# A change to a kernel

A Trainium2 kernel in raw Bass. Each change is traced through the code before it is run; then its result is given, and at the end why.

## The kernel

This version passes the check below. Parts that the changes do not touch are left out, as marked.

~~~python
import math
from contextlib import ExitStack
import concourse.bass as bass
from concourse import mybir
F32 = mybir.dt.float32
F32R = mybir.dt.float32r
BF16 = mybir.dt.bfloat16
ALU = mybir.AluOpType
ACT = mybir.ActivationFunctionType
AX = mybir.AxisListType
NB = 4
TOK = 256
CH = 2048
NI = 128
SC = 1.0 / float(128.0 ** 0.5)
BIG = -3.0e38
class Sems(dict):
    def __init__(self, nc, stack):
        super().__init__()
        self.nc, self.stack = nc, stack
    def __missing__(self, name):
        self[name] = self.stack.enter_context(self.nc.semaphore("s_" + name))
# ... lines 23 to 26 left out
    def wait_ge(self, sem, value):
        if value > self.made.get(sem.name, 0):
            self.engine.wait_ge(sem, value)
            self.made[sem.name] = value
def f32(ap):
    return ap.bitcast(F32)
# ... lines 33 to 53 left out
ROWS = {n: i for i, n in enumerate(("bo0", "bo1", "b2_0", "vb1", "ob1", "b2_1", "vb2", "ob2", "b2_2",
                                    "vb3", "ob3", "gamma", "beta"))}
NROW = len(ROWS)
QSCALE = {18: 0.25, 21: 1.0 / 16.0, 24: 8.0 ** -0.5}
SLOT = {**{c: c % 8 for c in range(16)}, 16: 0, 17: 1, 18: 2, 19: 3, 20: 4, 21: 5, 22: 6, 23: 7, 24: 5}
PIECES = [("c", 0, d) for d in range(2)]
PIECES += [("w", c, SLOT[c], j) for c in range(8) for j in range(4)]
PIECES += [("c", 1, d) for d in range(2)]
# ... lines 62 to 67 stand in the diff
    return PIECE_AT["c", half, 1] + 1
def pieces_at(t, place):
    if t <= 14:
        k = 7 + 2 * t + place
        return [k] if k < 36 else []
    if 55 <= t <= 70:
        return [36 + 2 * (t - 55) + place]
# ... lines 75 to 80 stand in the diff
    return pe.matmul(o, wl, xh, start=False, stop=last, skip_group_check=skip)
def ln_stats(dve, w, S, tag, k, src, scr, rms=False):
    st, mv, rs = scr["st"], scr["mv"], scr["rs"]
    dve.bn_stats(st[:, 0, :], src[:, 0, :])
    dve.bn_stats(st[:, 1, :], src[:, 1, :]).then_inc(S[tag + "_stats"])
# ... lines 86 to 88 left out
    if rms:
        w.wait_ge(S[tag + "_moments"], k + 1)
        dve.tensor_tensor(rs[:, 0:2], mv[:, :, 0], mv[:, :, 0], ALU.mult).then_inc(S[tag + "_square"])
        w.wait_ge(S[tag + "_square"], k - 19)
        dve.tensor_tensor(mv[:, :, 1], mv[:, :, 1], rs[:, 0:2], ALU.add).then_inc(S[tag + "_power"])
def ln_rsqrt(pool, w, S, tag, k, scr, eps, neghalf, rms=False):
# ... lines 95 to 100 left out
    pool.tensor_scalar(rs[:, 2:4], mv[:, :, 1], eps, None, ALU.add).then_inc(S[tag + "_eps"])
    w.wait_ge(S[tag + "_eps"], k + 1)
    pool.tensor_tensor(rs[:, 4:6], rs[:, 2:4], neghalf, ALU.pow).then_inc(S[tag + "_rsqrt"])
def ln_norm(dve, w, S, tag, k, src, scr, rms=False):
    mv, rs, xn = scr["mv"], scr["rs"], scr["xn"]
# ... lines 106 to 122 left out
class Memory:
    def __init__(self, nc, top):
        lo = -(-nc.sbuf_base // 32) * 32 + 32
# ... lines 126 to 130 left out
        for k, (lo, hi) in enumerate(self.free):
# ... lines 132 to 140 left out
        for lo, hi in sorted([p for p in self.free if p[1] > p[0]] + list(places)):
# ... lines 142 to 146 left out
class Tiles:
    def __init__(self, memory):
        self.memory, self.places = memory, []
    def __call__(self, name, shape, dt=F32):
        tile, place = self.memory.take(name, shape, dt)
        self.places.append(place)
        return tile
    def close(self):
        self.memory.give(self.places)
        self.places = []
class Common:
    def __init__(self, nc, top, dram):
        self.nc, self.dram = nc, dram
        self.S = Sems(nc, top)
        self.pe, self.act, self.dve, self.pool, self.sp = nc.tensor, nc.scalar, nc.vector, nc.gpsimd, nc.sync
        self.pe_w, self.act_w, self.dve_w = Waits(nc.tensor), Waits(nc.scalar), Waits(nc.vector)
        self.pool_w, self.sp_w = Waits(nc.gpsimd), Waits(nc.sync)
        self.memory = Memory(nc, top)
        self.W, self.slot = {}, {}
# ... lines 166 to 171 left out
    def give_slots(self, names):
        for n in names:
            self.slot[n].close()
    def give_part(self, n, columns):
        (lo, hi), = self.slot[n].places
        a, b, d, e = (lo + 4 * x for x in columns)
        self.memory.give([(a, b), (d, e)])
        self.slot[n].places = [(b, d), (e, hi)]
    def col(self, name, i, j=0, n=1):
        at = COLS[name, i][0] + j
# ... lines 182 to 188 stand in the diff
        src = c.dram["wts"][p[1]][:, 512 * p[3]:512 * p[3] + 512]
    c.sp.dma_start(c.stage[:, r, :], src).then_inc(S[f"ld_piece{r}"], 16)
def piece_parts(c, k):
    p = PIECES[k]
    src = c.stage[:, k % 4, :]
    if p[0] == "c":
        cc = slice(512 * p[1], 512 * p[1] + 512)
        return src, c.CTh[:, p[2], cc], c.CTl[:, p[2], cc], 1.0
    _, chunk, slot, j = p
    scale = (SC if chunk < 16 else QSCALE.get(chunk, 1.0)) if j == 0 else 1.0
    w = c.W[slot]
    return src, w[:, 512 * j:512 * j + 512], w[:, CH + 512 * j:CH + 512 * j + 512], scale
def piece_act(c, k):
    S, w = c.S, c.act_w
    src, hi, lo, scale = piece_parts(c, k)
    w.wait_ge(S[f"ld_piece{k % 4}"], 16 * (k // 4 + 1))
# ... lines 205 to 214 stand in the diff
        c.act.activation(hi, src, ACT.Identity, scale=scale).then_inc(S["act_split"])
    else:
        c.act.copy(hi, src).then_inc(S["act_split"])
def piece_dve(c, k):
    S, w = c.S, c.dve_w
    src, hi, lo, scale = piece_parts(c, k)
    w.wait_ge(S["act_split"], k + 1)
    if scale != 1.0:
        c.dve.scalar_tensor_tensor(out=lo, in0=src, scalar=scale, in1=f32(hi), op0=ALU.mult,
# ... lines 224 to 229 stand in the diff
        self.n_src = n_src
        self.ln = (8, 16, 20)[m]
        self.F, self.A2 = c.B[1:3], [c.B[3:5], [c.B[0], c.B[5]]]
# ... lines 233 to 235 left out
        self.sb = sb = c.tiles()
# ... lines 237 to 252 left out
def mlp_turn(c, s, b):
    S, w = c.S, c.pe_w
    w.wait_ge(S["ln_xn"], s.ln + b + 1)
    w.wait_ge(S["ld_ident"], 16)
    if b in (1, 3):
        w.wait_ge(S["m_hf"], 4 * s.m + (b + 1) // 2)
    turn4(c.pe, s.M[b], s.scr(c, b)["xn"], c.ident).then_inc(S["m_hT"])
def mlp_high(c, s, b):
    c.act_w.wait_ge(c.S["m_hf"], 4 * s.m + b + 1)
    c.act.copy(s.tokens(c, b)[0], s.scr(c, b)["xn"][:]).then_inc(c.S["m_hhi"])
def mlp_rsqrt(c, s, b):
    ln_rsqrt(c.pool, c.pool_w, c.S, "ln", s.ln + b, s.scr(c, b), 1e-6 if s.rms else 1e-5, c.neghalf, s.rms)
def mlp_ahead_dve(c, s, b, x):
    S, dve, w, m, scr = c.S, c.dve, c.dve_w, s.m, s.scr(c, b)
    src = s.src[:, 2 * b:2 * b + 2, :]
# ... lines 268 to 272 left out
    elif x == "scale":
# ... lines 274 to 277 left out
                z = dve.tensor_scalar(scr["xn"][:, d, :], ps, c.col("m_s", m, d), None, ALU.mult)
            else:
                z = dve.tensor_scalar(scr["xn"][:, d, :], ps, c.col("m_s", m, d), c.col("m_o", m, d), ALU.mult,
                                      ALU.add)
        z.then_inc(S["m_hf"])
    elif x == "parts":
        h, l = s.tokens(c, b)
        w.wait_ge(S["m_hhi"], 4 * m + b + 1)
        dve.tensor_tensor(l, scr["xn"][:], f32(h), ALU.subtract).then_inc(S["m_hlo"])
def mlp_sp(c, s, prev, nxt):
    sp, w, S = c.sp, c.sp_w, c.S
    before_end(c, w, prev)
    sp.dma_start(s.b2[:], c.dram["rows"][s.row]).then_inc(S["ld_b2"], 16)
    if s.m:
        spread_done(c, w, s.m)
    for i in sorted(s.pieces):
        for k in s.pieces[i]:
            piece_sp(c, k)
# ... lines 296 to 298 left out
def mlp_pe(c, s, prev, nxt):
    S, pe, w, m = c.S, c.pe, c.pe_w, s.m
    ca, cb = 16 + {0: 0, 1: 3, 2: 6}[m], 16 + {0: 1, 1: 4, 2: 7}[m]
# ... lines 302 to 308 stand in the diff
                w.wait_ge(S["act_exp"], NI)
                w.wait_ge(S["dve_max"], 2 * NI)
            else:
# ... lines 312 to 314 left out
        for d in range(2):
            o = d * 1024 + f * 128
            h, l = s.moving(c, g, d)
            z = mm3(pe, s.F[i % 2][:], W[:, o:o + 128], W[:, CH + o:CH + o + 128], h, l, d == 0, d == 1)
        z.then_inc(S["m_f1"])
    def fc2(i):
# ... lines 321 to 327 stand in the diff
                w.wait_ge(S["dve_v"], NI // 2)
                if g == 1:
                    w.wait_ge(S["dve_x"], 8)
                    w.wait_ge(S["dve_pt"], NI)
# ... lines 332 to 342 left out
    for i in range(17):
# ... lines 344 to 350 left out
        for b, x in NORMS.get(i, ()):
            if x == "turn":
                if b == 2 and m == 0:
                    w.wait_ge(S["dve_ot"], NI)
# ... lines 355 to 359 left out
def mlp_act(c, s, prev, nxt):
    S, act, w, m = c.S, c.act, c.act_w, s.m
    def gelu(i):
# ... lines 363 to 365 left out
        act.activation(s.G[:, i % 2, :], s.F[i % 2][:], s.gelu, bias=c.col("m_b1", m, f)).then_inc(S["m_gelu"])
# ... lines 367 to 381 left out
    S, dve, w, m = c.S, c.dve, c.dve_w, s.m
# ... lines 383 to 414 left out
    S, pool, w, m = c.S, c.pool, c.pool_w, s.m
# ... lines 416 to 442 left out
def mlp_end(c, w, m):
    S = c.S
    w.wait_ge(S["m_f2"], 16 * m + 16)
    w.wait_ge(S["m_gelu"], 16 * m + 16)
    w.wait_ge(S["m_x"], 4 * m + 4)
    w.wait_ge(S["m_xb"], 4 * m + 4)
    if m:
# ... lines 450 to 458 stand in the diff
    return i // 64, (i // 16) % 4, i % 16
class Attn:
    def __init__(self, c, sb):
        self.QTh, self.QTl = sb("QTh", [128, 2, 256], F32R), sb("QTl", [128, 2, 256], F32R)
        self.KT = sb("KT", [128, 2, 2, 258], F32R)
        self.Vh, self.Vl = sb("Vh", [128, 2, 2, 256], F32R), sb("Vl", [128, 2, 2, 256], F32R)
        self.E = sb("E", [128, 3, 2, 258])
# ... lines 466 to 484 stand in the diff
    for k in range(4):
        piece_sp(c, k)
# ... lines 487 to 498 stand in the diff
        for _ in range(n):
            pe.matmul(s.QKB[:, 0:256], c.units[:, 0:128], c.units[:], start=True, stop=True)
    def turn_x(n):
# ... lines 502 to 517 stand in the diff
            at = d * 256 + o
            mm3(pe, s.QKB[:, 0:256], W[:, at:at + 128], W[:, CH + at:CH + at + 128],
                c.hTh[:, d, x], c.hTl[:, d, x], d == 0, d == 1)
        for d in range(2):
            at = 512 + d * 256 + o
            m = mm3(pe, s.QKB[:, 256:512], W[:, at:at + 128], W[:, CH + at:CH + at + 128],
                    c.CTh[:, d, b * 256:b * 256 + 256], c.CTl[:, d, b * 256:b * 256 + 256], d == 0, d == 1)
        m.then_inc(S["pe_qk"])
    def values(i):
# ... lines 527 to 533 stand in the diff
            t0, at = b * 256 + t * 128, 1024 + d * 256
            m = mm3(pe, s.VB[:, t * 256:t * 256 + 256], c.CTh[:, d, t0:t0 + 128], c.CTl[:, d, t0:t0 + 128],
                    W[:, at:at + 256], W[:, CH + at:CH + at + 256], d == 0, d == 1)
        if t == 1:
            m.then_inc(S["pe_v"])
# ... lines 539 to 547 left out
    def turn_p(i):
        w.wait_ge(S["pool_p"], i + 1)
# ... lines 550 to 555 left out
    def attend(i):
# ... lines 557 to 560 left out
        w.wait_ge(S["dve_ot"], i)
        for k in range(2):
            m = mm3(pe, s.OTB[:, 0:256], s.Vh[:, j, k, o:o + 128], s.Vl[:, j, k, o:o + 128],
                    s.PTh[:, k, :], s.PTl[:, k, :], k == 0, k == 1)
        m.then_inc(S["pe_o"])
    def project(i):
        a, b, h = dec(i)
# ... lines 568 to 607 stand in the diff
    warm(25)
    queries_keys(0)
    for t in range(NI + 4):
        if t < NI:
# ... lines 612 to 639 stand in the diff
    def tokens_high(n):
        w.wait_ge(S["dve_hf"], n + 1)
        w.wait_ge(S["pe_qk"], 16 * (n - 1))
        act.copy(c.hTh[:, :, (n % 2) * 256:(n % 2) * 256 + 256], s.scr["xn"][:]).then_inc(S["act_hhi"])
    def queries_keys(i):
        a, b, h = dec(i)
# ... lines 646 to 649 left out
        act.activation(s.QTh[:, j, :], s.QKB[:, 0:256], ACT.Identity, bias=s.bqs[:, a, h:h + 1])
        act.activation(s.KT[:, j, 0, 0:256], s.QKB[:, 256:512], ACT.Identity, bias=c.col("bk", a, h)
                       ).then_inc(S["act_qk"])
    def exps(i):
# ... lines 654 to 656 left out
        for t, bank in enumerate((s.S0, s.S1)):
            w.wait_ge(S["dve_max"], 2 * i + t + 1)
# ... lines 659 to 668 stand in the diff
        act.copy(s.PTh[:], s.PTB[:]).then_inc(S["act_pt"])
# ... lines 670 to 685 stand in the diff
    queries_keys(0)
    for k in range(4, 7):
        piece_act(c, k)
# ... lines 689 to 712 stand in the diff
                mlp_high(c, nxt, b)
def attn_dve(c, s, nxt):
    S, dve, w = c.S, c.dve, c.dve_w
    xn = s.scr["xn"]
# ... lines 717 to 724 left out
    def norm(n):
        w.wait_ge(S["dve_hlo"], n)
        ln_norm(dve, w, S, "ln", n, batch_x(n), s.scr)
    def scaled(n):
        a = n // 4
        w.wait_ge(S["pe_hT"], n + 1)
        w.wait_ge(S["ld_cols"], 16)
# ... lines 732 to 734 left out
        m.then_inc(S["dve_hf"])
    def tokens_low(n):
        w.wait_ge(S["act_hhi"], n + 1)
        x = slice((n % 2) * 256, (n % 2) * 256 + 256)
        dve.tensor_tensor(c.hTl[:, :, x], xn[:], f32(c.hTh[:, :, x]), ALU.subtract).then_inc(S["dve_hlo"])
# ... lines 740 to 746 left out
    def queries_keys(i):
        a, b, h = dec(i)
        j = i % 2
        w.wait_ge(S["act_qk"], i + 1)
        dve.scalar_tensor_tensor(out=s.QTl[:, j, :], in0=s.QKB[:, 0:256], scalar=s.bqs[:, a, h:h + 1],
                                 in1=f32(s.QTh[:, j, :]), op0=ALU.add, op1=ALU.subtract)
# ... lines 753 to 762 stand in the diff
        w.wait_ge(S["act_exp"], i + 1)
        w.wait_ge(S["pool_p"], i - 3)
        dve.reciprocal(s.rl[:, r, :], s.ls[:, r, :]).then_inc(S["dve_rl"])
    def probs(i):
        w.wait_ge(S["act_pt"], i + 1)
# ... lines 768 to 793 stand in the diff
            w.wait_ge(S["dve_bk0"], 1)
        else:
            w.wait_ge(S["pool_kcol"], 64)
        dve.tensor_copy(s.BK[:, :, 0, 0], c.col("bias_k", a, 0, 16)).then_inc(S["dve_bk1"])
        w.wait_ge(S["dve_bk1"], a + 1)
        dve.tensor_tensor(s.BK[:, :, 1, 0], c.col("bias_k", a, 0, 16), f32(s.BK[:, :, 0, 0]), ALU.subtract
                          ).then_inc(S["dve_bk"])
    stats(0)
    piece_dve(c, 0)
    norm(0)
    piece_dve(c, 1)
    w.wait_ge(S["ld_cols"], 16)
    for a in range(2):
        dve.tensor_scalar(s.bqs[:, a, :], c.col("bq", a, 0, 16), SC, None, ALU.mult).then_inc(S["dve_bqs"])
    piece_dve(c, 2)
    scaled(0)
    piece_dve(c, 3)
# ... lines 811 to 814 left out
    for k in range(4, 7):
        piece_dve(c, k)
# ... lines 817 to 840 stand in the diff
                stats(n)
            if t % 16 == 8:
# ... lines 843 to 851 left out
def attn_pool(c, s, nxt):
    S, pool, w = c.S, c.pool, c.pool_w
    def rsqrt(n):
        ln_rsqrt(pool, w, S, "ln", n, s.scr, 1e-5, c.neghalf)
    def out_bias(n):
        b = n % 4
        w.wait_ge(S["ln_xn"], n + 1)
        w.wait_ge(S["ld_bo"], 16 * (n // 4 + 1))
        for t in range(2):
            m = pool.tensor_tensor(c.X[:, 2 * b + t, :], c.X[:, 2 * b + t, :], s.bo[:], ALU.add)
        m.then_inc(S["pool_xb"])
    def key_column(i):
        a, b, h = dec(i)
# ... lines 865 to 893 stand in the diff
            if t % 16 == 11:
                out_bias(t // 16 + 1)
        for b, x in AHEAD.get(t, ()):
            if x == "stats":
# ... lines 898 to 907 stand in the diff
WIDTH = {1: 1, 2: 1, 3: 2}
LAG = {1: 13, 2: 15, 3: 5}
# ... lines 910 to 915 left out
IN_MLP = {1: {0: ["mask"], 4: ["maskrow"], 6: ["k0", "k1", "kh", "kl"], 7: ["v0", "v1", "va", "k_out", "mask_out"],
              8: ["stats"], 9: ["norm"], 10: ["turn", "scale"], 11: ["th", "tl"], 12: ["q0", "q1", "qh", "ql"],
# ... lines 918 to 944 left out
        self.l, self.W, self.n_x, self.Y = l, c.W[sl], n_x, Y
# ... lines 946 to 960 left out
        self.ch = 16 + {1: 2, 2: 5, 3: 8}[l]
# ... lines 962 to 969 left out
        sb = self.main
# ... lines 971 to 987 left out
        self.vb, self.ob = sb("vb", [128, 256]), sb("ob", [128, 256])
# ... lines 989 to 992 left out
        sb = self.main
# ... lines 994 to 996 left out
        self.np = sb("np", [128, 2, 2, 2, self.G // 2, 2], F32R)
        self.rows = sb("rows", [128, 2, 128], F32R)
# ... lines 999 to 1002 left out
        sb = self.rest
        self.OS = sb("OS", [128, 2, self.nh // 4, 256])
        self.On = sb("On", [128, 2, 256])
        self.rl = sb("rl", [128, 2, self.nh])
        self.OTh, self.OTl = sb("OTh", [128, 2, 256], F32R), sb("OTl", [128, 2, 256], F32R)
# ... lines 1008 to 1045 left out
    S = c.S
# ... lines 1047 to 1051 left out
STAGED = {1: 92, 2: 96, 3: 103}
# ... lines 1053 to 1063 left out
def ones_values(c, s, j):
    n = s.nkt * s.nkv * 32 // 256
    c.act.copy(s.V[j][:].rearrange("p a b c -> p (a b c)").rearrange("p (a b) -> p a b", b=256),
               c.units[:].unsqueeze(1).broadcast_to([128, n, 256])).then_inc(c.S["ones_qv"])
def prep_bank_free(s, w, S, b, x):
# ... lines 1069 to 1071 left out
        before = order[order.index(x) - 1]
    elif b:
        before, k, b = HELD[l][min(b - 1, 1)][-1], k - 1, b - 1
    else:
        w.wait_ge(S["m_hf"], 4 * (l - 1) + 4)
# ... lines 1077 to 1089 left out
def heads_prep_sp(c, s, b, x):
    S, sp, w, dram, l = c.S, c.sp, c.sp_w, c.dram, s.l
# ... lines 1092 to 1097 left out
    def spread(P, rows, dst, n, sem):
        for y in range(2):
            at = slice(64 * y + n, 64 * y + n + 3 * d - 2, 3)
            src = P[64 * y:64 * y + 64] if rows == 128 else P[0:64, 0, :]
            sp.dma_start(f32(dst[at]), f32(src)).then_inc(S[sem], 16)
    if x == "mask" and l == 3:
# ... lines 1104 to 1106 left out
        sp.dma_start(s.M3[:, j], dram["mask3"][b].rearrange("(t p) s -> p t s", p=128)).then_inc(S[f"ld_m3{j}"], 16)
        sp.dma_start(s.MT[:, j], dram["mask3t"][b].rearrange("(s p) t -> p s t", p=128)).then_inc(S[f"ld_mt{j}"], 16)
    elif x == "mask":
        if b >= 2:
            w.wait_ge(S["mask_row"], s.pk(b) - 1)
        sp.dma_start(s.mraw[:, j, :], s.mask[b]).then_inc(S[f"ld_mask{j}"], 16)
        if b == 0:
            sp.dma_start(s.vb[:], dram["rows"][ROWS[f"vb{l}"]]).then_inc(S["ld_vb"], 16)
            sp.dma_start(s.ob[:], dram["rows"][ROWS[f"ob{l}"]]).then_inc(S["ld_ob"], 16)
    if x == "mask" and l == 3 and b == 0:
        sp.dma_start(s.vb[:], dram["rows"][ROWS[f"vb{l}"]]).then_inc(S["ld_vb"], 16)
        sp.dma_start(s.ob[:], dram["rows"][ROWS[f"ob{l}"]]).then_inc(S["ld_ob"], 16)
    elif x == "mask_out":
        w.wait_ge(S["mask_row"], s.pk(b) + 1)
        slot_free()
        for y in range(2):
            at = 64 * y + 3 * d
            sp.dma_start(f32(s.K[r][at:at + 1]), f32(s.mrow[0:s.KP, j, :])).then_inc(S[f"dma_mask{j}"], 16)
# ... lines 1125 to 1131 left out
    elif x == "k_out":
        slot_free()
        rows, K = 64 if l == 3 else 128, s.K[r][:, :, 0:256]
# ... lines 1135 to 1139 left out
    elif x == "x_out":
        slot_free()
        K = s.K[r][:, :, 256:512]
# ... lines 1143 to 1146 left out
        spread(s.xl, 128, K, 1, "dma_lx")
def heads_prep_pe(c, s, b, x):
    S, pe, w, l, W, ps = c.S, c.pe, c.pe_w, s.l, s.W, s.PB
# ... lines 1150 to 1156 stand in the diff
            z = mm3(pe, ps[:, m * 256:m * 256 + 256], W[:, o:o + 128], W[:, CH + o:CH + o + 128],
                    rh[:, e, :], rl[:, e, :], e == 0, e == 1)
        return z
    def k_at(m, e):
        return 512 + e * 256 + m * 128 if l != 3 else 1024 + e * 64
    def values(lh, ll, t0, t):
        wd = s.nkv * s.d
        for e in range(2):
            o = 1024 + e * 256 if l != 3 else 1152 + e * 64
            k = slice(t0 + t * 128, t0 + t * 128 + 128)
            z = mm3(pe, ps[:, t * 256:t * 256 + wd], lh[:, e, k], ll[:, e, k], W[:, o:o + wd],
                    W[:, CH + o:CH + o + wd], e == 0, e == 1)
        return z
    if x == "turn":
        prep_bank_free(s, w, S, b, "t")
        if l == 1:
            w.wait_ge(S["ln_xn"], 13 + b)
            turn4(pe, ps, c.scr["xn"], c.ident).then_inc(S["h_T"])
        else:
            w.wait_ge(S[s.n_x[0]], s.n_x[1] + b)
            turn4(pe, ps, c.X[:, 2 * b:2 * b + 2, :], c.ident).then_inc(S["h_T"])
# ... lines 1178 to 1202 left out
    elif x in ("v2", "v3"):
        prep_bank_free(s, w, S, b, "w")
        w.wait_ge(S["h_lo"], s.pk(b) + 1)
        z = values(hTh, hTl, 0, int(x[1]) - 2)
        if x == "v3":
            z.then_inc(S["pe_v1"])
def heads_prep_act(c, s, b, x):
    S, act, w, l = c.S, c.act, c.act_w, s.l
# ... lines 1211 to 1217 stand in the diff
        z.then_inc(S["h" + name])
    def tokens_free():
        if b == 0:
# ... lines 1221 to 1226 left out
    if x == "th" and l == 1:
        w.wait_ge(S["h_hf"], b + 1)
        tokens_free()
        act.copy(hTh, c.scr["xn"][:]).then_inc(S["h_hi"])
    elif x == "th":
        w.wait_ge(S["h_T"], s.pk(b) + 1)
        tokens_free()
        act.copy(hTh, s.PB[:].rearrange("p (a b) -> p a b", a=2)).then_inc(S["h_hi"])
# ... lines 1235 to 1237 left out
    elif x == "kh":
        rows = 64 if l == 3 else 128
# ... lines 1240 to 1242 left out
def heads_prep_dve(c, s, b, x):
    S, dve, w, l, d, nh = c.S, c.dve, c.dve_w, s.l, s.d, s.nh
# ... lines 1245 to 1252 left out
    def values(half):
        r, wd = b % s.NV, s.nkv * d
        w.wait_ge(S["ld_vb"], 16 * l)
        w.wait_ge(S["ones_qv"], ONES[l] + min(b, s.NV - 1) + 1)
        if b >= s.NV:
            w.wait_ge(S["t_pv"], s.o["pv"] + (b - s.NV + 1) * (nh // 4))
        for t in range(2):
            z = dve.tensor_tensor(s.V[r][:, 2 * half + t, :, 0:d],
                                  s.PB[:, t * 256:t * 256 + wd].rearrange("p (h d) -> p h d", d=d),
                                  s.vb[:, 0:wd].rearrange("p (h d) -> p h d", d=d), ALU.add)
        z.then_inc(S[f"v{half}"])
    if x == "maskparts":
# ... lines 1265 to 1270 left out
        dve.scalar_tensor_tensor(out=s.MTl[:, j, :], in0=raw, scalar=BIG, in1=f32(s.MTh[:, j, :]), op0=ALU.max,
                                 op1=ALU.subtract).then_inc(S["mask_low"])
# ... lines 1273 to 1280 left out
            z = dve.tensor_scalar(c.scr["xn"][:, e, :], s.PB[:, e * 256:e * 256 + 256], c.col("l_s", 1, e),
                                  c.col("l_o", 1, e), ALU.mult, ALU.add)
        z.then_inc(S["h_hf"])
    elif x == "tl":
        w.wait_ge(S["h_hi"], s.pk(b) + 1)
        src = c.scr["xn"][:] if l == 1 else s.PB[:].rearrange("p (a b) -> p a b", a=2)
        dve.tensor_tensor(hTl, src, f32(hTh), ALU.subtract).then_inc(S["h_lo"])
    elif x == "ql":
        low("q", s.pk(b), lambda m: s.qbs[:, m:m + 1], s.qh, s.ql, 128, 2)
    elif x == "kl":
        rows = 64 if l == 3 else 128
        if b == 0:
            dve.tensor_scalar(s.qbs[:], c.col("qb", l, 0, 2), QSCALE[s.ch], None, ALU.mult).then_inc(S["qbs"])
# ... lines 1294 to 1303 left out
    S, pool, w, l, j = c.S, c.pool, c.pool_w, s.l, b % 2
# ... lines 1305 to 1324 left out
def heads_post_pe(c, s, b, x):
    S, pe, w, l, W = c.S, c.pe, c.pe_w, s.l, s.W
# ... lines 1327 to 1338 left out
    elif x == "onT":
        w.wait_ge(S["h_on"], s.po(b + 1, 0))
        turn4(pe, s.MB, s.On, c.ident).then_inc(S["h_onT"])
# ... lines 1342 to 1351 left out
def heads_post_act(c, s, b, x):
    S, w = c.S, c.act_w
    if x == "oth":
        w.wait_ge(S["h_onT"], s.pk(b) + 1)
        w.wait_ge(S["h_c"], s.pk(b))
        c.act.copy(s.OTh[:], s.MB[:]).then_inc(S["h_oth"])
def heads_post_dve(c, s, b, x):
    S, dve, w, d, nh = c.S, c.dve, c.dve_w, s.d, s.nh
    if x[:2] == "on" and x != "onT":
# ... lines 1361 to 1363 left out
        rl = s.rl[:, t, 16 * u:16 * u + 16]
        w.wait_ge(S["h_po"], s.po(b, q) + 1)
        w.wait_ge(S["h_onT"], s.pk(b))
        dve.reciprocal(rl, v[:, :, d]).then_inc(S["h_rl"])
        w.wait_ge(S["h_rl"], s.po(b, q) + 1)
        dve.tensor_tensor(s.On[:, t, 16 * d * u:16 * d * u + 16 * d].rearrange("p (h d) -> p h d", d=d),
                          v[:, :, 0:d], rl.unsqueeze(2).broadcast_to([128, 16, d]), ALU.mult).then_inc(S["h_on"])
# ... lines 1371 to 1375 left out
    elif x == "y":
# ... lines 1377 to 1379 left out
        dve.tensor_tensor(Yb, s.MB[:].rearrange("p (a b) -> p a b", a=2), Yb, ALU.add).then_inc(S["h_y"])
# ... lines 1381 to 1386 left out
def heads_post_pool(c, s, b, x):
    S, pool, w = c.S, c.pool, c.pool_w
    if x == "fstats":
        ln_rsqrt(pool, w, S, "ln", 24 + b, c.scr, 1e-6, c.neghalf)
    elif x == "fnorm":
        xn, Yo = c.scr["xn"], s.Yo[:, b % 2]
# ... lines 1393 to 1397 left out
        pool.tensor_tensor(Yo[:, 1, :], xn[:, 1, :], s.gam[:], ALU.mult).then_inc(S["f_mul"])
        w.wait_ge(S["f_mul"], b + 1)
        pool.tensor_tensor(Yo[:, 0, :], Yo[:, 0, :], s.bet[:], ALU.add)
        pool.tensor_tensor(Yo[:, 1, :], Yo[:, 1, :], s.bet[:], ALU.add).then_inc(S["f_out"])
def heads_sp(c, s):
    S, sp, w, dram, l = c.S, c.sp, c.sp_w, c.dram, s.l
    mlp_end(c, w, l - 1)
    if l == 3:
        sp.dma_start(s.gam[:], dram["rows"][ROWS["gamma"]]).then_inc(S["ld_gam"], 16)
        sp.dma_start(s.bet[:], dram["rows"][ROWS["beta"]]).then_inc(S["ld_bet"], 16)
# ... lines 1408 to 1420 left out
    S, pe, w, l = c.S, c.pe, c.pe_w, s.l
# ... lines 1422 to 1532 left out
def heads_act(c, s, nxt):
    S, act, w, l = c.S, c.act, c.act_w, s.l
# ... lines 1535 to 1541 left out
    def attended(gi):
# ... lines 1543 to 1546 left out
        act.copy(s.OS[:, j, g, :], s.OB[:, 0:256]).then_inc(S["t_os"])
    def maxima_rows(g):
# ... lines 1549 to 1551 left out
        act.copy(s.rows[0:4 * s.G, g % 2, :], s.RB[0:4 * s.G, 0:128]).then_inc(S["t_rows"])
    mlp_end(c, w, l - 1)
    if l == 3:
        w.wait_ge(S["ld_ident"], 16)
        act.copy(s.identR[:], c.ident[:]).then_inc(S["ident_r"])
# ... lines 1557 to 1582 left out
    S, dve, w, l = c.S, c.dve, c.dve_w, s.l
# ... lines 1584 to 1617 left out
def heads_pool(c, s, nxt):
    S, pool, w, l = c.S, c.pool, c.pool_w, s.l
    def maxima_parts(g):
        n, nm, np = s.o["g"] + g + 1, s.nm[:, g % 4].rearrange("p (q y) t -> p y q t", y=2), s.np[:, g % 2]
        w.wait_ge(S["t_mx"], s.mx((g + 1) * s.G))
        w.wait_ge(S["t_rT"], n - 2)
        pool.tensor_copy(np[:, :, 0], nm).then_inc(S["t_nh"])
        w.wait_ge(S["t_nh"], n)
        pool.tensor_tensor(np[:, :, 1], nm, f32(np[:, :, 0]), ALU.subtract).then_inc(S["t_np"])
    def maxima_rows(g):
        b, pair, n = g * s.G // s.nh, g * s.G % s.nh // 2, s.G // 2
        w.wait_ge(S["t_rows"], s.o["g"] + g + 1)
        for y in range(2):
            at = 64 * y + s.R
            pool.dma_start(f32(s.Q[b % s.NR][at:at + 2, pair:pair + n, :]),
                           f32(s.rows[4 * n * y:4 * n * y + 4 * n, g % 2, :])).then_inc(S[f"dma_rows{g % 2}"], 16)
    mlp_end(c, w, l - 1)
    ones_keys(c, s, 1)
    for n in range(s.steps()):
# ... lines 1637 to 1645 left out
        b, steps = s.posts_at(n - 1)
        for x in steps:
            heads_post_pool(c, s, b, x)
# ... lines 1649 to 1657 stand in the diff
        c.X = sb("X", [128, NB * 2, 256])
        c.ident = sb("ident", [128, 128])
        c.cols = sb("cols", [128, NCOL])
# ... lines 1661 to 1718 left out
def layouts(i):
    import numpy as np
    A = {n: np.asarray(v) for n, v in i.items()}
# ... lines 1722 to 1741 left out
    chunks.append(np.concatenate([dt(w).reshape(128, 512) for w in (
        dh(A["L1_xattn_q_w"], 16), dh(A["L1_xattn_k_w"], 16), A["L1_xattn_v_w"],
        A["L1_xattn_cproj_w"])], 1))
    chunks += mlp(A["L1_xattn_fc_w"], A["L1_xattn_proj_w"])
    kv = A["L2_xattn_kv_w"]
    chunks.append(np.concatenate([dt(w).reshape(128, 512) for w in (
        dh(A["L2_xattn_q_w"], 16), dh(kv[:, 0::2], 16), kv[:, 1::2], A["L2_xattn_out_w"])], 1))
# ... lines 1749 to 1753 left out
    wts = np.ascontiguousarray(np.stack(chunks))
    def pc(v):
        return v.reshape(-1, 128).T
    cs = []
    for a in (1, 2):
        for n in (f"ln{a}_scale", f"ln{a}_offset", f"bq{a}", f"bk{a}", f"bv{a}", f"bias_k{a}", f"bias_v{a}"):
            cs.append(pc(A["L0_xattn_" + n].reshape(-1)))
    cs += [pc(A["L0_xattn_ln_mlp_scale"]), pc(A["L0_xattn_ln_mlp_offset"]), pc(A["L0_xattn_b_fc1"])]
    cs += [pc(A["L1_xattn_ln2_w"]), pc(A["L1_xattn_ln2_b"]), pc(A["L1_xattn_fc_b"])]
    cs += [pc(A["L2_xattn_postnorm_w"]), np.zeros((128, 2), np.float32), pc(A["L2_xattn_mlp_b1"])]
    cs += [pc(A["L1_xattn_ln1_w"]), pc(A["L1_xattn_ln1_b"])]
# ... lines 1765 to 1770 stand in the diff
    cols = np.ascontiguousarray(np.concatenate(cs, 1))
    vb3 = np.zeros(256, np.float32)
    vb3[:64] = A["L3_xattn_bv"]
    rows = np.stack([A["L0_xattn_bo1"], A["L0_xattn_bo2"], A["L0_xattn_b_fc2"], A["L1_xattn_v_b"],
                     A["L1_xattn_cproj_b"], A["L1_xattn_proj_b"], kvb[1::2], A["L2_xattn_out_b"],
                     A["L2_xattn_mlp_b2"], vb3, A["L3_xattn_bo"], A["L3_xattn_gamma"], A["L3_xattn_beta"]])
    rows = np.ascontiguousarray(np.broadcast_to(rows[:, None, :], (NROW, 128, 256)))
    ctx = np.ascontiguousarray(A["ctx_2048"].reshape(1024, 256).T)
    m1 = np.ascontiguousarray(np.broadcast_to(A["mask_BxS2_bf1"].view(np.uint8)[:, None, :], (4, 128, 256)))
    m2 = np.ascontiguousarray(np.broadcast_to(A["mask_BxS2_ik0"][:, None, :], (4, 128, 256)))
    m3 = np.ascontiguousarray(A["mask_Bx1xSxS2_ff0"][:, 0])
    m3t = np.ascontiguousarray(A["mask_Bx1xSxS2_ff0"][:, 0].transpose(0, 2, 1))
# ... lines 1783 to 1789 stand in the diff
    from concourse.bass_utils import run_bass_kernel_spmd
    nc = bacc.Bacc("TRN2", target_bir_lowering=False, num_devices=1)
    arrays, args = {}, []
    for name, a in layouts(inputs).items():
        arrays[f"in_{name}"] = a
        args.append(nc.dram_tensor(f"in_{name}", a.shape, mybir.dt.from_np(a.dtype), kind="ExternalInput").ap())
    out = nc.dram_tensor("out_0", (4, 256, 256), F32, kind="ExternalOutput").ap()
    program(nc, *args, out)
    r = run_bass_kernel_spmd(nc, [arrays], core_ids=[0])
    return r.results[0]["out_0"]
~~~

## The check

Each version is built for the chip and then run in the instruction-level simulator with its race detector on. The run must end, and the outputs must be finite and agree with the reference within bounds. A version can fail by a data race, a semaphore race, a deadlock, NaN or inf, wrong values, a read of memory that it has not written, or a refusal by the build. The simulator fills memory that was never written with NaN and refuses most reads of bytes that still belong to an earlier tile.

## Change 1, to the kernel above

~~~diff
--- before.py
+++ after.py
@@ -62,6 +62,7 @@
 PIECES += [("w", c, SLOT[c], j) for c in range(8, 24) for j in range(4)]
 PIECES += [("w", 24, SLOT[24], j) for j in range(3)]
 PIECE_AT = {p: k for k, p in enumerate(PIECES)}
+ON_POOL = set(range(9, 92, 2))
 def chunk_done(c, j):
     return PIECE_AT["w", c, SLOT[c], j] + 1
 def ctx_done(half):
@@ -75,6 +76,11 @@
     if 119 <= t <= 130:
         return [68 + 2 * (t - 119) + place]
     return []
+def split_done(S, w, n):
+    on_pool = sum(k in ON_POOL for k in range(n))
+    w.wait_ge(S["dve_split"], n - on_pool)
+    if on_pool:
+        w.wait_ge(S["pool_split"], on_pool)
 def mm3(pe, o, wh, wl, xh, xl, first, last, skip=False):
     pe.matmul(o, wh, xh, start=first, stop=False, skip_group_check=skip)
     pe.matmul(o, wh, xl, start=False, stop=False, skip_group_check=skip)
@@ -182,7 +188,8 @@
         return self.cols[:, at:at + n]
 def piece_sp(c, k):
     S, r, p = c.S, k % 4, PIECES[k]
-    c.sp_w.wait_ge(S["dve_split"], k - 3)
+    if k > 3:
+        split_done(S, c.sp_w, k - 3)
     if p[0] == "c":
         src = c.dram["ctx"][128 * p[2]:128 * p[2] + 128, 512 * p[1]:512 * p[1] + 512]
     else:
@@ -205,10 +212,8 @@
     p = PIECES[k]
     if p[0] == "w" and 8 <= p[1] < 16:
         w.wait_ge(S["pe_w"], 48 + 2 * p[2] + 2)
-        w.wait_ge(S["pe_cst"], 1)
     if p[0] == "w" and 16 <= p[1] < 22:
         w.wait_ge(S["pe_w"], 112 + 2 * p[2] + 2)
-        w.wait_ge(S["pe_cst"], 2)
     if p[0] == "w" and p[1] == 24:
         w.wait_ge(S["h_c"], 8)
     if scale != 1.0:
@@ -224,6 +229,11 @@
                                    op1=ALU.subtract).then_inc(S["dve_split"])
     else:
         c.dve.tensor_tensor(lo, src, f32(hi), ALU.subtract).then_inc(S["dve_split"])
+def piece_pool(c, k):
+    S, w = c.S, c.pool_w
+    src, hi, lo, scale = piece_parts(c, k)
+    w.wait_ge(S["act_split"], k + 1)
+    c.pool.tensor_tensor(lo, src, f32(hi), ALU.subtract).then_inc(S["pool_split"])
 class Mlp:
     def __init__(self, c, m, gelu, wa, wb, row, src, rms, n_src, pieces):
         self.m, self.gelu, self.wa, self.wb, self.row, self.src, self.rms = m, gelu, wa, wb, row, src, rms
@@ -302,7 +312,7 @@
     def fc1(i):
         g, f = i // 8, i % 8
         W = c.W[s.wa]
-        w.wait_ge(S["dve_split"], chunk_done(ca, 2 + f // 4))
+        split_done(S, w, chunk_done(ca, 2 + f // 4))
         w.wait_ge(S["m_hlo"], 4 * m + 2 * g + 2)
         if i < 2:
             if m == 0:
@@ -321,7 +331,7 @@
         g, f = i // 8, i % 8
         W = c.W[s.wb]
         w.wait_ge(S["m_gl"], 16 * m + i + 1)
-        w.wait_ge(S["dve_split"], chunk_done(cb, f // 2))
+        split_done(S, w, chunk_done(cb, f // 2))
         if f == 0:
             if m == 0:
                 w.wait_ge(S["dve_kl"], NI)
@@ -450,9 +460,9 @@
         w.wait_ge(S["h_y"], 4 * m)
         w.wait_ge(S["h_xb"], 4 * m)
     if m == 1:
-        w.wait_ge(S["dve_split"], 96)
+        split_done(S, w, 96)
     if m == 2:
-        w.wait_ge(S["dve_split"], 103)
+        split_done(S, w, 103)
 AHEAD = {114: [(0, "stats")], 115: [(0, "norm")], 116: [(0, "turn"), (0, "scale")], 118: [(0, "parts")],
          119: [(1, "stats")], 120: [(1, "norm")], 121: [(1, "turn"), (1, "scale")], 128: [(1, "parts")]}
 def dec(i):
@@ -466,19 +476,24 @@
         self.PTh, self.PTl = sb("PTh", [128, 2, 256], F32R), sb("PTl", [128, 2, 256], F32R)
         self.OTh, self.OTl = sb("OTh", [128, 256], F32R), sb("OTl", [128, 256], F32R)
         self.nm, self.ls, self.rl = (sb(n, [128, 4, 2]) for n in ("nm", "ls", "rl"))
-        self.pb = sb("pb", [128, 2, 2, 32])
-        self.pbT, self.Cst = sb("pbT", [128, 256]), sb("Cst", [128, 256])
-        self.BVh, self.BVl = sb("BVh", [128, 400], F32R), sb("BVl", [128, 400], F32R)
+        self.U = sb("U", [128, 3, 2, 256])
         self.BK = sb("BK", [128, 16, 2, 2], F32R)
         self.bqs = sb("bqs", [128, 2, 16])
         self.bo = sb("bo", [128, 256])
         self.scr = c.scr
         self.accB, self.S0, self.S1, self.QKB, self.VB, self.PTB, self.OTB, self.MISC = c.B
+def at_values(m):
+    return m // 32, m % 8
 def attn_sp(c, s):
     S, sp, w, dram = c.S, c.sp, c.sp_w, c.dram
     def load_x(b):
         sp.dma_start(c.X[:, 2 * b:2 * b + 2, :], dram["x"][b].rearrange("(t p) d -> p t d", p=128)
                      ).then_inc(S[f"ld_x{b}"], 16)
+    def value_rows(m):
+        a, p = at_values(m)
+        w.wait_ge(S["dve_vb"], m - 2)
+        sp.dma_start(s.U[:, m % 3], dram["vrows"][8 * a + p].rearrange("p (a b) -> p a b", a=2)
+                     ).then_inc(S[f"ld_u{m % 3}"], 16)
     load_x(0)
     sp.dma_start(c.ident[:], dram["ident"]).then_inc(S["ld_ident"], 16)
     sp.dma_start(c.cols[:], dram["cols"]).then_inc(S["ld_cols"], 16)
@@ -487,12 +502,20 @@
     sp.dma_start(s.bo[:], dram["rows"][ROWS["bo0"]]).then_inc(S["ld_bo"], 16)
     for b in range(1, NB):
         load_x(b)
-    for k in range(4, 40):
+    for k in range(4, 11):
         piece_sp(c, k)
-    w.wait_ge(S["pool_xb"], 4)
-    sp.dma_start(s.bo[:], dram["rows"][ROWS["bo1"]]).then_inc(S["ld_bo"], 16)
-    for k in range(40, 92):
-        piece_sp(c, k)
+    value_rows(0)
+    value_rows(1)
+    for t in range(NI):
+        for place in range(2):
+            for k in pieces_at(t, place):
+                if k + 4 < 92:
+                    piece_sp(c, k + 4)
+        if t % 2 == 0 and t // 2 + 2 < NI // 2:
+            value_rows(t // 2 + 2)
+        if t == 48:
+            w.wait_ge(S["pool_xb"], 4)
+            sp.dma_start(s.bo[:], dram["rows"][ROWS["bo1"]]).then_inc(S["ld_bo"], 16)
 def attn_pe(c, s, nxt):
     S, pe, w = c.S, c.pe, c.pe_w
     def warm(n):
@@ -502,16 +525,14 @@
         w.wait_ge(S["ln_xn"], n + 1)
         w.wait_ge(S["ld_ident"], 16)
         w.wait_ge(S["dve_hf"], n)
-        w.wait_ge(S["act_pbT"], n - 1)
-        w.wait_ge(S["act_cst"], (n + 2) // 4)
         turn4(pe, s.MISC, s.scr["xn"], c.ident).then_inc(S["pe_hT"])
     def queries_keys(i):
         a, b, h = dec(i)
         ch, p, o = 8 * a + h // 2, h // 2, (h % 2) * 128
         n, W = 4 * a + b, c.W[h // 2]
         x = slice((n % 2) * 256, (n % 2) * 256 + 256)
-        w.wait_ge(S["dve_split"], chunk_done(ch, 1))
-        w.wait_ge(S["dve_split"], ctx_done(b // 2))
+        split_done(S, w, chunk_done(ch, 1))
+        split_done(S, w, ctx_done(b // 2))
         w.wait_ge(S["dve_hlo"], n + 1)
         w.wait_ge(S["dve_kl"], i)
         for d in range(2):
@@ -527,7 +548,7 @@
         a, b, h = dec(i)
         p, t = h // 2, i % 2
         W = c.W[p]
-        w.wait_ge(S["dve_split"], chunk_done(8 * a + p, 2))
+        split_done(S, w, chunk_done(8 * a + p, 2))
         if t == 0:
             w.wait_ge(S["dve_v"], i // 2)
         for d in range(2):
@@ -568,40 +589,14 @@
         n, p = i // 16, h // 2
         W, o = c.W[p], 1536 + (h % 2) * 256
         w.wait_ge(S["dve_ot"], i + 1)
-        w.wait_ge(S["dve_split"], chunk_done(8 * a + p, 3))
+        split_done(S, w, chunk_done(8 * a + p, 3))
         if h == 0:
             w.wait_ge(S["dve_x"], n)
         for t in range(2):
             m = mm3(pe, s.accB[:, t * 256:t * 256 + 256], s.OTh[:, t * 128:t * 128 + 128],
                     s.OTl[:, t * 128:t * 128 + 128], W[:, o:o + 256], W[:, CH + o:CH + o + 256],
-                    h == 0 and t == 0, False, skip=True)
+                    h == 0 and t == 0, h == 15, skip=True)
         m.then_inc(S["pe_w"])
-    def turn_pb(n):
-        w.wait_ge(S["pool_p"], 16 * n + 16)
-        w.wait_ge(S["dve_hf"], min(n + 2, 8))
-        w.wait_ge(S["act_cst"], n // 4 + 1)
-        if n == 7:
-            w.wait_ge(S["m_hf"], 2)
-        for t in range(2):
-            m = pe.transpose(s.MISC[0:32, t * 128:t * 128 + 128], s.pb[:, n % 2, t, :], c.ident[:])
-        m.then_inc(S["pe_pbT"])
-    def close(n):
-        w.wait_ge(S["act_pbT"], n + 1)
-        w.wait_ge(S["act_cst"], n // 4 + 1)
-        for t in range(2):
-            m = pe.matmul(s.accB[:, t * 256:t * 256 + 256], s.pbT[:, t * 128:t * 128 + 128], s.Cst[:],
-                          start=False, stop=True, skip_group_check=True)
-        m.then_inc(S["pe_close"])
-    def value_biases(a):
-        w.wait_ge(S["dve_bv"], a + 1)
-        w.wait_ge(S["dve_split"], chunk_done(8 * a + 7, 3))
-        w.wait_ge(S["dve_hf"], 4 * a + 2)
-        w.wait_ge(S["act_pbT"], 4 * a)
-        for h in range(16):
-            W, o = c.W[h // 2], 1536 + (h % 2) * 256
-            m = mm3(pe, s.MISC[:, 0:256], s.BVh[:, 17 * h:17 * h + 128], s.BVl[:, 17 * h:17 * h + 128],
-                    W[:, o:o + 256], W[:, CH + o:CH + o + 256], h == 0, h == 15)
-        m.then_inc(S["pe_cst"])
     w.wait_ge(S["units"], 1)
     warm(28)
     turn_x(0)
@@ -612,28 +607,20 @@
             scores(t)
         if t + 1 < NI:
             queries_keys(t + 1)
+        if t >= 4:
+            project(t - 4)
         if t < NI:
             values(t)
-        if t >= 4:
-            project(t - 4)
-            if (t - 4) % 16 == 15:
-                close((t - 4) // 16)
-            if (t - 3) % 16 == 15:
-                turn_pb((t - 3) // 16)
         if 3 <= t < NI + 3:
             attend(t - 3)
         if 2 <= t < NI + 2:
             turn_p(t - 2)
         if t % 16 == 9 and t // 16 < 7:
             turn_x(t // 16 + 1)
-        if t % 64 == 15:
-            value_biases(t // 64)
         for b, x in AHEAD.get(t, ()):
             if x == "turn":
                 if b == 0:
                     w.wait_ge(S["dve_hf"], 8)
-                    w.wait_ge(S["act_pbT"], 7)
-                    w.wait_ge(S["act_cst"], 2)
                 mlp_turn(c, nxt, b)
 def attn_act(c, s, nxt):
     S, act, w = c.S, c.act, c.act_w
@@ -659,10 +646,10 @@
             m = act.activation(s.E[:, i % 3, t, 0:257], bank[:, 0:257], ACT.Exp, bias=s.nm[:, r, t:t + 1],
                                accum_out=s.ls[:, r, t:t + 1])
         m.then_inc(S["act_exp"])
-    def values(i):
-        w.wait_ge(S["pe_v"], i // 2 + 1)
-        w.wait_ge(S["pe_o"], i - 3)
-        act.copy(s.Vh[:, (i // 2) % 2], s.VB[:]).then_inc(S["act_v"])
+    def values(m):
+        w.wait_ge(S["dve_vb"], m + 1)
+        w.wait_ge(S["pe_o"], 2 * m - 2)
+        act.copy(s.Vh[:, m % 2], s.VB[:]).then_inc(S["act_v"])
     def probs(i):
         w.wait_ge(S["pe_pT"], i + 1)
         w.wait_ge(S["pe_o"], i)
@@ -670,16 +657,8 @@
     def heads_out(i):
         w.wait_ge(S["pe_o"], i + 1)
         w.wait_ge(S["pe_w"], i)
-        act.copy(s.OTh[:], s.OTB[:, 0:256]).then_inc(S["act_ot"])
-    def turned_pb(n):
-        w.wait_ge(S["pe_pbT"], n + 1)
-        w.wait_ge(S["pe_close"], n)
-        w.wait_ge(S["pool_init"], 3)
-        act.copy(s.pbT[0:32, :], s.MISC[0:32, 0:256]).then_inc(S["act_pbT"])
-    def biases(a):
-        w.wait_ge(S["pe_cst"], a + 1)
-        w.wait_ge(S["pe_close"], 4 * a)
-        act.copy(s.Cst[:], s.MISC[:, 0:256]).then_inc(S["act_cst"])
+        a, b, h = dec(i)
+        act.activation(s.OTh[:], s.OTB[:, 0:256], ACT.Identity, bias=c.col("bias_v", a, h)).then_inc(S["act_ot"])
     for k in range(4):
         piece_act(c, k)
     tokens_high(0)
@@ -689,24 +668,20 @@
     for t in range(NI + 4):
         for k in pieces_at(t, 0):
             piece_act(c, k)
+        if t % 2 == 0 and 0 < t <= NI:
+            values(t // 2 - 1)
         if t + 1 < NI:
             queries_keys(t + 1)
         if t < NI:
             exps(t)
-            if t % 2 == 1:
-                values(t)
         for k in pieces_at(t, 1):
             piece_act(c, k)
-        if t >= 4 and (t - 3) % 16 == 15:
-            turned_pb((t - 3) // 16)
         if 3 <= t < NI + 3:
             heads_out(t - 3)
         if 2 <= t < NI + 2:
             probs(t - 2)
         if t % 16 == 11 and t // 16 < 7:
             tokens_high(t // 16 + 1)
-        if t % 64 == 15:
-            biases(t // 64)
         for b, x in AHEAD.get(t, ()):
             if x == "parts":
                 w.wait_ge(S["pe_qk"], 112 + 16 * b)
@@ -753,10 +728,15 @@
         dve.scalar_tensor_tensor(out=s.KT[:, j, 1, 0:256], in0=s.QKB[:, 256:512], scalar=c.col("bk", a, h),
                                  in1=f32(s.KT[:, j, 0, 0:256]), op0=ALU.add, op1=ALU.subtract
                                  ).then_inc(S["dve_kl"])
-    def values(i):
-        j = (i // 2) % 2
-        w.wait_ge(S["act_v"], i // 2 + 1)
-        dve.tensor_tensor(s.Vl[:, j], s.VB[:].rearrange("p (a b) -> p a b", a=2), f32(s.Vh[:, j]),
+    def values_less(m):
+        vb = s.VB[:].rearrange("p (a b) -> p a b", a=2)
+        w.wait_ge(S["pe_v"], m + 1)
+        w.wait_ge(S["pool_u"], m + 1)
+        dve.tensor_tensor(vb, vb, s.U[:, m % 3, 0].unsqueeze(1).broadcast_to([128, 2, 256]), ALU.add
+                          ).then_inc(S["dve_vb"])
+    def values(m):
+        w.wait_ge(S["act_v"], m + 1)
+        dve.tensor_tensor(s.Vl[:, m % 2], s.VB[:].rearrange("p (a b) -> p a b", a=2), f32(s.Vh[:, m % 2]),
                           ALU.subtract).then_inc(S["dve_v"])
     def sums(i):
         r = i % 4
@@ -768,26 +748,15 @@
         dve.tensor_tensor(s.PTl[:], s.PTB[:].rearrange("p (a b) -> p a b", a=2), f32(s.PTh[:]), ALU.subtract
                           ).then_inc(S["dve_pt"])
     def heads_out(i):
+        a, b, h = dec(i)
         w.wait_ge(S["act_ot"], i + 1)
-        dve.tensor_tensor(s.OTl[:], s.OTB[:, 0:256], f32(s.OTh[:]), ALU.subtract).then_inc(S["dve_ot"])
+        dve.scalar_tensor_tensor(out=s.OTl[:], in0=s.OTB[:, 0:256], scalar=c.col("bias_v", a, h), in1=f32(s.OTh[:]),
+                                 op0=ALU.add, op1=ALU.subtract).then_inc(S["dve_ot"])
     def residual(n):
-        w.wait_ge(S["pe_close"], n + 1)
+        w.wait_ge(S["pe_w"], 16 * n + 16)
         w.wait_ge(S["pool_xb"], n + 1)
         dve.tensor_tensor(batch_x(n), s.accB[:].rearrange("p (a b) -> p a b", a=2), batch_x(n), ALU.add
                           ).then_inc(S["dve_x"])
-    def value_biases(a):
-        bvf = xn[:].rearrange("p a b -> p (a b)")[:, 0:400]
-        w.wait_ge(S["dve_hlo"], 3 * a + 1)
-        w.wait_ge(S["pe_cst"], a)
-        dve.memset(bvf, 0.0).then_inc(S["dve_bv0"])
-        w.wait_ge(S["dve_bv0"], a + 1)
-        w.wait_ge(S["ld_cols"], 16)
-        dve.tensor_tensor(bvf[:, 0:18 * 15 + 1:18], c.col("bias_v", a, 0, 16), c.col("bv", a, 0, 16), ALU.subtract)
-        dve.tensor_copy(bvf[:, 16:16 + 17 * 15 + 1:17], c.col("bv", a, 0, 16)).then_inc(S["dve_bv1"])
-        w.wait_ge(S["dve_bv1"], a + 1)
-        dve.tensor_copy(s.BVh[:], bvf).then_inc(S["dve_bv2"])
-        w.wait_ge(S["dve_bv2"], a + 1)
-        dve.tensor_tensor(s.BVl[:], bvf, f32(s.BVh[:]), ALU.subtract).then_inc(S["dve_bv"])
     def key_biases(a):
         if a == 0:
             dve.memset(f32(s.BK[:]), 0.0).then_inc(S["dve_bk0"])
@@ -817,24 +786,26 @@
     for t in range(NI + 4):
         if t < NI:
             maxima(t)
+        if t % 2 == 0 and 0 < t <= NI:
+            values(t // 2 - 1)
         for k in pieces_at(t, 0):
-            piece_dve(c, k)
+            if k not in ON_POOL:
+                piece_dve(c, k)
         if t + 1 < NI:
             queries_keys(t + 1)
         if t < NI:
             if t % 2 == 1:
-                values(t)
+                values_less(t // 2)
             sums(t)
         for k in pieces_at(t, 1):
-            piece_dve(c, k)
+            if k not in ON_POOL:
+                piece_dve(c, k)
         if t >= 4 and (t - 4) % 16 == 15:
             residual((t - 4) // 16)
         if 3 <= t < NI + 3:
             heads_out(t - 3)
         if 2 <= t < NI + 2:
             probs(t - 2)
-        if t in (1, 50):
-            value_biases(t // 50)
         if t // 16 < 7:
             n = t // 16 + 1
             if t % 16 == 7:
@@ -865,29 +836,31 @@
         w.wait_ge(S["pe_s"], i - 1)
         w.wait_ge(S["dve_bk"], a + 1)
         pool.tensor_copy(s.KT[:, i % 2, :, 256:258], f32(s.BK[:, h])).then_inc(S["pool_kcol"])
+    def value_rows(m):
+        w.wait_ge(S[f"ld_u{m % 3}"], 16 * (m // 3 + 1))
+        pool.tensor_tensor(s.U[:, m % 3, 0], s.U[:, m % 3, 0], s.U[:, m % 3, 1], ALU.subtract).then_inc(S["pool_u"])
     def probs(i):
-        a, b, h = dec(i)
-        r, n = i % 4, i // 16
+        r = i % 4
         w.wait_ge(S["dve_rl"], i + 1)
-        w.wait_ge(S["pool_init"], 2)
-        w.wait_ge(S["pe_pbT"], n - 1)
-        pool.tensor_tensor(s.pb[:, n % 2, :, h], s.E[:, i % 3, :, 256], s.rl[:, r, :], ALU.mult)
         for t in range(2):
             m = pool.tensor_scalar(s.E[:, i % 3, t, 0:256], s.E[:, i % 3, t, 0:256], s.rl[:, r, t:t + 1], None,
                                    ALU.mult)
         m.then_inc(S["pool_p"])
-    pool.memset(s.pb[:], 0.0).then_inc(S["pool_init"])
-    w.wait_ge(S["pool_init"], 1)
-    pool.memset(s.pb[:, :, :, 16:17], 1.0).then_inc(S["pool_init"])
-    pool.memset(s.pbT[:], 0.0).then_inc(S["pool_init"])
     rsqrt(0)
     out_bias(0)
     key_column(0)
+    value_rows(0)
     for t in range(NI + 4):
         if t + 1 < NI:
             key_column(t + 1)
+        if t % 2 == 1 and t // 2 + 1 < NI // 2:
+            value_rows(t // 2 + 1)
         if t < NI:
             probs(t)
+        for place in range(2):
+            for k in pieces_at(t, place):
+                if k in ON_POOL:
+                    piece_pool(c, k)
         if t // 16 < 7:
             if t % 16 == 7:
                 rsqrt(t // 16 + 1)
@@ -898,10 +871,10 @@
                 mlp_rsqrt(c, nxt, b)
 def attn_end(c, w):
     S = c.S
-    w.wait_ge(S["pe_close"], 8)
+    w.wait_ge(S["pe_w"], NI)
     w.wait_ge(S["act_split"], 92)
     w.wait_ge(S["act_ot"], NI)
-    w.wait_ge(S["dve_split"], 92)
+    split_done(S, w, 92)
     w.wait_ge(S["dve_x"], 8)
     w.wait_ge(S["pool_p"], NI)
 RING = {1: (3, 3), 2: (2, 2), 3: (2, 2)}
@@ -1150,7 +1123,7 @@
     hTh, hTl, ctx = c.hTh[:, :, 0:256], c.hTl[:, :, 0:256], slice(b * 256, b * 256 + 256)
     def weights():
         for j in range(3 if l == 3 else 4):
-            w.wait_ge(S["dve_split"], chunk_done(s.ch, j))
+            split_done(S, w, chunk_done(s.ch, j))
     def project(at, rh, rl, m):
         for e in range(2):
             o = at(m, e)
@@ -1211,7 +1184,7 @@
     hTh = c.hTh[:, :, 0:256]
     def high(name, idx, bias, P, rows, n):
         w.wait_ge(S["p" + name], idx + 1)
-        w.wait_ge(S["dve_split"], STAGED[l])
+        split_done(S, w, STAGED[l])
         w.wait_ge(S["dma_h" + name], 64 * idx)
         for m in range(n):
             z = act.activation(P[0:rows, m, :], s.PB[0:rows, m * 256:m * 256 + 256], ACT.Identity, bias=bias(m))
@@ -1649,9 +1622,9 @@
         for b, x in s.norms(n - 1):
             if x == "stats":
                 mlp_rsqrt(c, nxt, b)
-def program(nc, x_in, ctx_in, mask1, mask2, mask3, mask3t, wts, cols_in, rows_in, ident_in, out):
+def program(nc, x_in, ctx_in, mask1, mask2, mask3, mask3t, wts, cols_in, rows_in, vrows, ident_in, out):
     dram = {"x": x_in, "ctx": ctx_in, "mask1": mask1, "mask2": mask2, "mask3": mask3, "mask3t": mask3t, "wts": wts,
-            "cols": cols_in, "rows": rows_in, "ident": ident_in, "out": out}
+            "cols": cols_in, "rows": rows_in, "vrows": vrows, "ident": ident_in, "out": out}
     with ExitStack() as top:
         c = Common(nc, top, dram)
         S, sb = c.S, c.tiles()
@@ -1765,6 +1738,9 @@
     cs += [pc(dh(A["L1_xattn_q_b"], 16)), pc(dh(A["L1_xattn_k_b"], 16))]
     kvb = A["L2_xattn_kv_b"]
     cs += [pc(dh(A["L2_xattn_q_b"], 16)), pc(dh(kvb[0::2], 16))]
+    vrows = np.stack([np.concatenate([A[f"L0_xattn_{n}{a}"].reshape(8, 256) for n in ("bv", "bias_v")], 1)
+                      for a in (1, 2)]).reshape(16, 512)
+    vrows = np.ascontiguousarray(np.broadcast_to(vrows[:, None, :], (16, 128, 512)))
     kb = np.zeros((128, 2), np.float32)
     kb[0:64, 0] = hd(A["L3_xattn_bk"], 8)
     cs += [pc(dh(A["L3_xattn_bq"], 32)), kb]
@@ -1783,7 +1759,7 @@
     return {"x": np.ascontiguousarray(A["x"]), "ctx": ctx,
             "mask1": m1,
             "mask2": m2, "mask3": m3, "mask3t": m3t,
-            "wts": wts, "cols": cols, "rows": rows, "ident": np.eye(128, dtype=np.float32)}
+            "wts": wts, "cols": cols, "rows": rows, "vrows": vrows, "ident": np.eye(128, dtype=np.float32)}
 def kernel(**inputs):
     import concourse.bacc as bacc
     import numpy as np
~~~

### Trace

1. Hunks, in order.
- `ON_POOL` = odd pieces 9..91; `split_done` waits on `dve_split` and the new `pool_split`; it replaces every printed `dve_split` wait (SP, MLP, attention, heads) but the one that goes with `value_biases`.
- `piece_act` drops the `pe_cst` waits; new `piece_pool` writes `lo` on GpSimd.
- `Attn` drops `pb`, `pbT`, `Cst`, `BVh`, `BVl`; adds `U` [128, 3, 2, 256].
- `attn_sp`: `value_rows` loads `vrows` into `U`; piece loads are interleaved by `t`.
- `attn_pe`: `turn_pb`, `close`, `value_biases` go; `project` stops at `h == 15` and moves before `values`.
- `attn_act`: `values(m)` waits on `dve_vb` and moves to even `t`; `heads_out` adds `bias_v`.
- `attn_dve`: `values_less` adds `U` into PSUM `VB`; `residual` waits on `pe_w`.
- `attn_pool`: `value_rows` subtracts inside `U`; odd pieces; memsets go.
- `attn_end`, `program`, `layouts`: new waits and the `vrows` input.

2. Does `piece_pool` lose a scale? It ignores `scale`, which differs from 1.0 only at `j == 0`. Indices: context 0,1; chunks 0..7 at 2+4c+j; context 34,35; chunks 8..23 at 36+4(c-8)+j; chunk 24 at 100..102, total 103, matching `STAGED[3]`. Both bases are even and 4c is even, so `j == 0` always has even k. Pool pieces are j = 1, j = 3 and context piece 35, all scale 1.0. All operands are SBUF.

3. Is the output dtype of `piece_pool` legal? `CTl` and `W` are matmul operands of the float32r family (declarations left out). The passing code has `pool.tensor_tensor(np[:, :, 1], nm, f32(np[:, :, 0]), ALU.subtract)` with `np` F32R, the same form on the same engine; the Trainium skill does not say more on GpSimd float32r outputs. A small residual risk of refusal stays.

4. `split_done` counts. DVE handles 0..8, then even pieces in rising order; Pool handles 9, 11, ... in rising order. n = 10: on_pool 1, waits `dve_split` 9, `pool_split` 1. n = 92: 42 odd values 9..91, so 50 and 42. n = 103: 61 and 42; pieces 92..102 stay on DVE. `pieces_at` gives 7..35 for t ≤ 14, 36..67 for t 55..70, 68..91 for t 119..130, so Pool's loop to t = 131 reaches piece 91. Each semaphore has one incrementing engine.

5. SP piece loads. Prologue 4..10; the loop loads k+4: 11..39 for t ≤ 14, 40..71 for t 55..70, 72..91 for t 119..127 (t = 127 gives k = 84, 85, loading 88, 89). At t = 127: 68 + 16 = 84 and 85. The SP loop is `for t in range(NI)`, so t ends at 127.

6. Are pieces 90 and 91 ever loaded? They need k = 86, 87, which `pieces_at` returns at t = 128 (68 + 2·9 = 86). `range(NI)` stops at 127. The old code had `for k in range(40, 92)`. The last loads: t = 119 → 72, 73; t = 123 → 80, 81; t = 127 → 88, 89. Pieces 90 and 91 are issued nowhere in `attn_sp`.

7. Does another printed place load them? `mlp_sp` runs `piece_sp` for `s.pieces[i]`; in the passing version attention loaded up to 91, and `attn_end` waits `act_split` 92, so those lists start at 92; the diff does not change them. `mlp_sp` also begins with `before_end(c, w, prev)`, whose body is left out.

8. Follow it to the consumers. ACT loops `for t in range(NI + 4)`; at t = 130 `pieces_at(130, 0)` is 68 + 22 = 90. `piece_act(c, 90)` runs `w.wait_ge(S["ld_piece2"], 16 * (90 // 4 + 1))` = 368. Slot 2 has received pieces 2, 6, ..., 86: 22 loads, 352. The 23rd increment can come only from a later load into slot 2, piece 94. `piece_sp(c, 94)` first runs `split_done(S, c.sp_w, 91)`, which needs `dve_split` ≥ 91 − 41 = 50. DVE's 50th piece is 90 (0..8 is nine, 10..90 is forty-one). `piece_dve(c, 90)` waits `act_split` ≥ 91, which is the increment of `piece_act(90)` itself. ACT waits on SP, SP on DVE, DVE on ACT: a closed cycle on every schedule. Piece 91 stalls alike on `ld_piece3` at 352 against 368.

9. Is something met before t = 130? The `U` ring. SP `value_rows(m)` waits `dve_vb` ≥ m − 2, so `values_less(m − 3)`, the last reader of slot m % 3, is complete; it waited `pool_u` ≥ m − 2, covering Pool's access. m = 3 waits 1; m = 63 waits 61. SP issues m = 0, 1, then t/2 + 2 up to 63 at t = 122. Pool waits `ld_u{m%3}` at 16(m//3 + 1), one load in flight per slot. Pool covers m = 0, then 1..63 at odd t up to 125. The ring is ordered.

10. Early cycles through SP order? SP at step t waits `dve_vb` ≥ t/2, given by DVE at step t − 1, and `split_done(k + 1)` for pieces of step t. Pool needs row m at step 2m − 1, issued at SP step 2m − 4, which depends on Pool's pieces of step 2m − 4 only. Piece k + 4 is consumed two steps later. `pool_xb` ≥ 4 comes at Pool t = 43, before SP t = 48. No backward dependence appears.

11. Bank `VB`. PE writes at t = 2m, 2m + 1 after `dve_v` ≥ m; `values_less(m)` waits `pe_v` ≥ m + 1; ACT `values(m)` waits `dve_vb` ≥ m + 1; DVE `values(m)` waits `act_v` ≥ m + 1. The chain is serial. `values_less` reads and writes fp32 PSUM with one PSUM input, as the Trainium skill's page PSUM — Partial Sum Buffer requires. `Vh[:, m % 2]` is reused after `pe_o` ≥ 2m − 2, when `attend(2m − 3)` is complete. PE `values(2m + 2)` at step 2m + 2 needs DVE `values(m)`, placed after `maxima(2m + 2)`, whose `scores` precedes it on PE. ACT `values(m)` stands first in that step and needs `attend(2m − 3)` from PE step 2m, which closes the question.

12. Values. With p the 256 normalised probabilities and pb the bias one, sum p + pb = 1, so p·(V + bv − bias_v) + bias_v equals p·(V + bv) + pb·bias_v. `at_values`: i = 2m gives a = m // 32 and p = m % 8, row 8a + p. `residual(n)` waits `pe_w` ≥ 16n + 16, after the last `project`. The removed `pe_cst` waits guarded reads that are gone; `MISC` keeps `dve_hf` ≥ n. `U` takes 6144 bytes against 512 + 2048 + 3200 = 5760 freed.

13. Weighing. Steps 9 to 12 show ordered accesses and matching arithmetic through t = 127. Step 8 shows a wait on `ld_piece2` that no reachable increment meets, certain on every schedule. A refusal under step 3 would come earlier but has no printed support. The forecast is a deadlock at ACT step t = 130, on piece 90.

Verdict before the run: it deadlocks (chance of passing: 3 in 100).

### Result

The version deadlocked.

~~~text
DeadlockException: Deadlock detected!
simulate(): machine quiescent with 22 timeline(s) still parked — deadlock:
  core 0 I-10906: parked on SemWait { wait: SyncWait { sync_type: semaphore, id: 140, ant_name: Some("s_act_split"), wait_mode: sem_ge_imm, wait_value: Some(91), wait_reg: None }, receive_overhead_ns: 7 }
  core 0 I-11830: parked on SemWait { wait: SyncWait { sync_type: semaphore, id: 140, ant_name: Some("s_act_split"), wait_mode: sem_ge_imm, wait_value: Some(92), wait_reg: None }, receive_overhead_ns: 35 }
  core 0 I-11853: parked on SemWait { wait: SyncWait { sync_type: semaphore, id: 137, ant_name: Some("s_pe_w"), wait_mode: sem_ge_imm, wait_value: Some(128), wait_reg: None }, receive_overhead_ns: 0 }
  core 0 I-6524: parked on SemWait { wait: SyncWait { sync_type: semaphore, id: 134, ant_name: Some("s_dve_ot"), wait_mode: sem_ge_imm, wait_value: Some(128), wait_reg: None }, receive_overhead_ns: 29 }
[cut]
~~~

## Trying a fix

Step 8 found this fault. The waits on s_act_split for 91 and 92 match pieces 90 and 91, which attn_sp never loads; the waits on s_dve_ot and s_pe_w for 128 follow because ACT stops before heads_out(127). The rest of the message is cut.

~~~diff
--- before.py
+++ after.py
@@ -507,5 +507,5 @@
     value_rows(0)
     value_rows(1)
-    for t in range(NI):
+    for t in range(NI + 4):
         for place in range(2):
             for k in pieces_at(t, place):
~~~

At t = 128, k = 86 and 87 now load pieces 90 and 91, after split_done(87) and split_done(88), which need only pieces up to 87. ACT consumes them at t = 130. The guard k + 4 < 92 stops later loads, and t // 2 + 2 < NI // 2 stops value_rows. No allocation grows. The risk left is a fault past t = 127 that the deadlock hid, perhaps in left-out lines. Chance of passing: 85 in 100.

The patched version passed the check.

The run confirms that pieces 90 and 91 now arrive and that the check finds no second fault behind the deadlock; the patched version was not run on a chip. The patch cures the fault: t = 128 issues the two missing loads, and the guards drop the rest. It gives up no overlap and no part of the change. Two `piece_sp` calls after the loop would serve as well.

## Why change 1 failed

The rule comes from the code: every piece that ACT waits for must be loaded by SP. Before the change the flat loops `for k in range(4, 40)` and `for k in range(40, 92)` named every piece from 4 to 91, whatever the step count. A chip would hang too (not run): the Trainium skill's page Debugging Trainium Hangs names unsatisfiable semaphore waits as a cause of hangs.

The trace in hindsight. Step 6 decided it; step 8's 352 against 368 holds.

Step 5 is false in "72..91 for t 119..127": the loads are 72..89, as step 6 shows. Step 10 is false in "Pool's pieces of step 2m − 4 only": `value_rows(m)` also needs `dve_vb` ≥ m − 2 through `values_less(m − 3)`; that lies earlier and is harmless. Step 10's "consumed two steps later" also fails for pieces 36..39 and 68..71, which are consumed only at t = 55, 56 and t = 119, 120; a later use is harmless. Step 11 is false in "stands first in that step": where `pieces_at(t, 0)` is not empty, `piece_act` comes before ACT's `values(m)`; the patched version keeps that order and passes.

Step 7 inferred the left-out `s.pieces` lists. Step 8 placed SP at `piece_sp(c, 94)`; SP likely stops earlier, in the left-out `before_end`, still behind DVE.

The patched version keeps `piece_pool`, so step 3's refusal doubt is settled for the build and the simulator.

To carry over. When a flat range of loads is folded into a step loop with a look-ahead offset, compute the last index that the producer's loop bound issues and compare it with the last index that the consumers' loops wait for.
